# A change to a kernel

A Trainium2 kernel in raw Bass. Each change is traced through the code before it is run; then its result is given, and at the end why.

## The inputs

From the reference program:

~~~python
kernel_name = 'mk_vit_tower_d2_tok_img256_r4_b7e58d'
~~~

The reference program's inputs, by name, type and shape:

~~~text
x: float32 [8, 3, 128, 128]
L0_tok_Wp: float32 [768, 64]
L0_tok_bp: float32 [64]
L0_tok_W1: float32 [2, 64]
L0_tok_b1: float32 [64]
L0_tok_W2: float32 [64, 64]
L0_tok_b2: float32 [64]
L0_attn_gamma: float32 [64]
L0_attn_beta: float32 [64]
L0_attn_Wq: float32 [64, 256]
L0_attn_Wk: float32 [64, 256]
L0_attn_Wv: float32 [64, 256]
L0_attn_Wg: float32 [64, 256]
L0_attn_bg: float32 [256]
L0_attn_Wo: float32 [256, 64]
L0_attn_bo: float32 [64]
L0_ffn_Wr: float32 [64, 64]
L0_ffn_br: float32 [64]
L0_ffn_W1: float32 [64, 64, 128]
L0_ffn_b1: float32 [64, 128]
L0_ffn_W2: float32 [64, 128, 64]
L0_ffn_b2: float32 [64, 64]
L1_attn_W1: float32 [64, 64]
L1_attn_W2: float32 [64, 64]
L1_attn_bias: float32 [64]
L1_attn_memory_weights: float32 [41, 64]
L1_ffn_route_id: int32 [64]
L1_ffn_Wi: float32 [128, 64]
L1_ffn_bi: float32 [128]
L1_ffn_Wr: float32 [2, 16, 128, 128]
L1_ffn_br: float32 [2, 16, 128]
L1_ffn_Ws: float32 [2, 1, 128, 128]
L1_ffn_bs: float32 [2, 1, 128]
L1_ffn_Wo: float32 [64, 128]
L1_ffn_bo: float32 [64]
~~~

## The kernel

This version passes the check below. Parts that the changes do not touch are left out, as marked.

~~~python
from contextlib import ExitStack
import concourse.bass as bass
from concourse import mybir
F32 = mybir.dt.float32
F32R = mybir.dt.float32r
BF16 = mybir.dt.bfloat16
I32 = mybir.dt.int32
U32 = mybir.dt.uint32
ALU = mybir.AluOpType
ACT = mybir.ActivationFunctionType
AX = mybir.AxisListType
P = 128
B, CH, IMG, PATCH = 8, 3, 128, 16
NP = IMG // PATCH
T = NP * NP
N = B * T
J = N // P
TJ = T // J
D = 64
HEADS, HC = 8, 32
E, HID = 64, 128
TAPS = 40
PAIRS = TAPS // 2 + 1
NL, NE = 2, 16
EPS = 1e-5
SCALE = 1.0 / (HC ** 0.5) / (T ** 0.5)
POS = dict(grid=(3, N), pos_w1=(3, D))
EARLY = dict(ident=(P, P), fold=(P, D), pos_w2=(D + 2, D), gamma=(P, 1), beta=(P, 1),
             bg=(P, HEADS), expert_no=(P, E), off_head=(D, D), part_no=(P, 1), bo_row=(P, D))
LATE = dict(route=(P, T), wr=(D + 1, E), b1_t=(HID, E), b2e=(E, D), w2c=(P, D), mw_t=(P, PAIRS + 1), w1c=(D, D),
            bias_row=(P, D), wi_t=(D, HID), bi=(HID, 1), bs=(HID, NL), ws=(HID, NL * HID), br=(NE, NL * HID),
            wo2_t=(HID, D), bo2_row=(P, D))
KB = CH * PATCH * PATCH // P
PAIR_BANKS = (3, 5, 6, 4, 1, 7)
RING = len(PAIR_BANKS)
SUM_PAIR = E // 2 - RING
SUM_BANK = PAIR_BANKS[SUM_PAIR % RING]
PE_PAIRS = 11
HALVES = (slice(0, N // 2), slice(N // 2, N))
X2_BANKS, X3_BANKS, X4_BANKS = (4, 6), (1, 4), (5, 6)
O_BANKS = (7, 6, 1, 4)
WI_BANKS = (1, 4)
FFN_BANKS = (7, 0)
GATE_STEP = 4
TURN_STEP = 3
PEELED = 2
WARM = dict(start=9, embedding=3, norm_0=9, turned_0=4, softmax=1, att_turned=3, gating=1, norm_1=6,
            turned_1=4, norm_2=10, turned_2=2, filter=1, norm_3=2, turned_3=1, layer=4)
def build_tower(nc, I, out):
    with ExitStack() as ctx:
        def sb(name, shape, dt=F32):
            return ctx.enter_context(nc.sbuf_tensor(name, shape, dt))
        def sem(name):
            return ctx.enter_context(nc.semaphore(name))
        bank = [ctx.enter_context(nc.psum_tensor(f"bank{i}", [P, 512], F32)) for i in range(8)]
        gates_dram = nc.dram_tensor("gates_dram", (E, N), F32, kind="Internal")
# ... lines 57 to 59 left out
        def part(tile, table, name):
            at = 0
            for n, (rows, cols) in table.items():
                if n == name:
                    return tile[0:rows, at:at + cols]
                at += cols
        ident = part(early, EARLY, "ident")
# ... lines 67 to 78 left out
        wr = part(late, LATE, "wr")
        b1_t = part(late, LATE, "b1_t")
        b2e = part(late, LATE, "b2e")
# ... lines 82 to 92 left out
        wide = sb("wide", [P, 8 * N])
# ... lines 94 to 100 left out
        h1 = sb("h1", [P, J, D])
# ... lines 102 to 129 left out
        o4 = gexp
        wo_diag = sb("wo_diag", [P, HEADS, J * D])
        x2_one = sb("x2_one", [D + 1, N])
        x_ab = sb("x_ab", [P, 2, N], F32R)
        w1_raw = sb("w1_raw", [P, E // 2, HID])
        w1_hl = sb("w1_hl", [P, E, HID], F32R)
        w2e = sb("w2e", [HID, E, D])
        top8 = sb("top8", [P, J, 8])
        top_i = sb("top_i", [P, J, 8], U32)
# ... lines 139 to 144 left out
        comb = sb("comb", [P, J, E])
        gates_sb = room[:, 0:RING * N].rearrange("p (i n) -> p i n", i=RING)
        c_t = room[0:D, 9 * N:10 * N]
        hb = wide[:, 0:4 * N].rearrange("p (u n) -> p u n", u=4)
        prod = wide[:, 4 * N:6 * N].rearrange("p (i n) -> p i n", i=2)
        half = sb("half", [P, N])
        mw_rel = sb("mw_rel", [P, PAIRS])
# ... lines 152 to 156 left out
        route_f = sb("route_f", [P, NP, B])
        route_x = sb("route_x", [P, N])
        mask_t = sb("mask_t", [NE, N])
        wr_t = w1_raw
        ws_t = sb("ws_t", [HID, NL, HID])
        x4_t = room[0:D, 8 * N:9 * N]
        hf = wide[:, 4 * N:7 * N].rearrange("p (l n) -> p l n", l=NL + 1)
        hm = wide[:, 0:4 * N].rearrange("p (u n) -> p u n", u=4)
        dma = {n: sem("dma_" + n) for n in ("pos", "early", "late", "wp", "qkvg", "wo", "w2e", "wr_t", "gates_out", "out")}
        dma_x = [sem(f"dma_x{k}") for k in range(KB // 2)]
        dma_gates = [sem(f"dma_gates{u}") for u in range(RING)]
        dma_w1 = [sem(f"dma_w1_{k}") for k in range(8)]
        zeroed = sem("zeroed")
        pool_step = sem("pool_step")
        dve_step = sem("dve_step")
# ... lines 172 to 194 left out
        h1_made = sem("h1_made")
        x2_turned = sem("x2_turned")
        x2_kept = sem("x2_kept")
        x_split = sem("x_split")
        x_high = sem("x_high")
        ws_kept = sem("ws_kept")
        wr_summed = sem("wr_summed")
        logit_made = sem("logit_made")
# ... lines 203 to 205 left out
        comb_ready = sem("comb_ready")
        c_turned = sem("c_turned")
        c_kept = sem("c_kept")
        w1_split = sem("w1_split")
        h_made = sem("h_made")
        h_relu = sem("h_relu")
        out_made = sem("out_made")
        prod_ready = sem("prod_ready")
        acc_ready = sem("acc_ready")
        logits_read = sem("logits_read")
# ... lines 216 to 238 left out
        def _(sp):
            sp.dma_start(wp[:, :, :], I["wp"]).then_inc(dma["wp"], 16)
            for k in range(KB // 2):
                sp.dma_start(patches[:, 2 * k:2 * k + 2, :], I["patches"][:, 2 * k:2 * k + 2, :]).then_inc(dma_x[k], 16)
            sp.dma_start(early[:, :], I["early"]).then_inc(dma["early"], 16)
            sp.dma_start(w_qkvg[:, :, :, :], I["qkvg"]).then_inc(dma["qkvg"], 16)
            def load_w1(k):
                if k >= 4:
                    sp.wait_ge(w1_split, k - 3)
                for r in range(2):
                    sp.dma_start(w1_raw[r * D:(r + 1) * D, (k % 4) * 8:(k % 4 + 1) * 8, :],
                                 I["w1"][:, 8 * k:8 * k + 8, :]).then_inc(dma_w1[k], 16)
            for k in range(4):
                load_w1(k)
            sp.dma_start(wo_diag[:, :, :], I["wo_diag"]).then_inc(dma["wo"], 16)
            sp.dma_start(late[:, :], I["late"]).then_inc(dma["late"], 16)
            sp.dma_start(w2e[:, :, :], I["w2e"]).then_inc(dma["w2e"], 16)
            for k in range(4, 8):
                load_w1(k)
            def spread(i, u, used):
                if used is not None:
                    sp.wait_ge(prod_ready, used)
                for r in range(2):
                    sp.dma_start(gates_sb[r * D:(r + 1) * D, u, :],
                                 gates_dram.ap()[bass.ds(i * 2 + r, 1), :].to_broadcast([D, N])).then_inc(dma_gates[u], 16)
            sp.wait_ge(c_kept, 1)
            sp.dma_start(gates_dram.ap(), c_t[:, :]).then_inc(dma["gates_out"], 16)
            sp.wait_ge(dma["gates_out"], 16)
            for i in range(RING):
                spread(i, i, None)
            sp.wait_ge(w1_split, 8)
            sp.dma_start(wr_t[:, :, :], I["wr_t"]).then_inc(dma["wr_t"], 16)
            with sp.Fori(1, E // 2 // RING) as g:
                for u in range(RING):
                    spread(g * RING + u, u, g * RING + (u - RING + 1))
            for i in range(E // 2 // RING * RING, E // 2):
                spread(i, i % RING, i - RING + 1)
            sp.wait_ge(h4_ready, 1)
            sp.dma_start(out, h4[:, :, :]).then_inc(dma["out"], 16)
            sp.wait_ge(dma["out"], 16)
        @block.gpsimd
        def _(pool):
            steps = [0]
            def kept(ins):
                steps[0] += 1
                ins.then_inc(pool_step, 1)
                pool.wait_ge(pool_step, steps[0])
            filled = [0]
            def fill(tile, value):
                filled[0] += 1
                nc.gpsimd.memset(tile, value).then_inc(zeroed, 1)
                pool.wait_ge(zeroed, filled[0])
            fill(zeros[:, :], 0.0)
            fill(pos_hid[D:D + 2, :], 1.0)
            fill(eps[:, 0:1], EPS)
            fill(eps[:, 1:2], EPS * EPS)
            fill(x2_one[D:D + 1, :], 1.0)
            fill(xp[D:P, 0:B], 0.0)
            def split_w1(k):
                es = slice(k * E // 8, (k + 1) * E // 8)
                raw = slice((k % 4) * 8, (k % 4 + 1) * 8)
                pool.wait_ge(dma_w1[k], 32)
                kept(nc.gpsimd.tensor_scalar(w1_hl[:, es, :], w1_raw[:, raw, :], 1.0, 0.0, ALU.mult, ALU.add))
                nc.gpsimd.tensor_tensor(w1_hl[D:P, es, :], w1_raw[D:P, raw, :], w1_hl[D:P, es, :].bitcast(F32),
                                        ALU.subtract).then_inc(w1_split, 1)
                pool.wait_ge(w1_split, k + 1)
            pool.wait_ge(dma["late"], 16)
            kept(nc.gpsimd.tensor_tensor(mw_rel[:, :], mw_t[:, 0:PAIRS], mw_t[:, PAIRS:PAIRS + 1].to_broadcast([P, PAIRS]), ALU.subtract))
            kept(nc.gpsimd.tensor_tensor(wc[:, :, :], mw_rel[:, 0:PE_PAIRS].unsqueeze(2).to_broadcast([P, PE_PAIRS, D]),
                                         w2c.unsqueeze(1).to_broadcast([P, PE_PAIRS, D]), ALU.mult))
            kept(nc.gpsimd.tensor_copy(wc[0:D, 0, :], w1c))
            nc.gpsimd.tensor_tensor(w_total[:, :], mw_t[0:D, PAIRS:PAIRS + 1].to_broadcast([D, D]), w2c[0:D],
                                    ALU.mult).then_inc(wc_ready, 1)
            pool.wait_ge(wc_ready, 1)
            for k in range(8):
                split_w1(k)
            pool.wait_ge(dma["wr_t"], 16)
            pool.wait_ge(ws_kept, 1)
            for q in range(NL * NE // 4):
                ns = slice(4 * q, 4 * q + 4)
                nc.gpsimd.tensor_tensor(wr_t[:, ns, :], wr_t[:, ns, :], ws_t[:, q // (NE // 4), :].unsqueeze(1).to_broadcast([HID, 4, HID]),
                                        ALU.add).then_inc(wr_summed, 1)
                pool.wait_ge(wr_summed, q + 1)
        @block.scalar
        def _(act):
            A = nc.scalar.activation
            def root(n, scale, which):
                act.wait_ge(var_ready, J * (n + 1))
                A(std[:, :], mean_var[:, :, 1], ACT.Sqrt, bias=eps[:, which:which + 1], scale=scale).then_inc(std_ready, 1)
            def load_table(func, k):
                A(table_turn[:, k:k + 1], eps[:, 0:1], func).then_inc(table_step, 1)
            act.dma_start(pos_table[:, :], I["pos"]).then_inc(dma["pos"], 16)
            act.wait_ge(zeroed, 6)
            load_table(ACT.Sqrt, 0)
            act.wait_ge(pos_made, 1)
            A(pos_hid[0:D, :], bank[3][0:D, :], ACT.Relu).then_inc(pos_relu, 1)
            act.wait_ge(emb_made, 1)
            for cols in HALVES:
                A(emb_half[:, cols], bank[0][:, cols], ACT.Copy).then_inc(emb_kept, 1)
            root(0, 1.0 + EPS, 1)
            load_table(ACT.Exp, 1)
            act.wait_ge(x1_turned, 1)
            A(mn_t[:, :, :].rearrange("p q n -> p (q n)"), bank[4][:, 0:2 * P], ACT.Identity, bias=beta, scale=gamma).then_inc(mn_a, 1)
            act.wait_ge(x_norm, 1)
            for h in range(HEADS):
                act.wait_ge(proj_made, 1 + h // 4)
                A(gexp[:, h, :, :].rearrange("p l b -> p (l b)"), bank[6 + h // 4][:, (h % 4) * P:(h % 4 + 1) * P], ACT.Exp,
                  bias=neg_bg[:, h:h + 1], scale=-1.0).then_inc(proj_act, 1)
            for m, dst in enumerate((q4, k4, v4)):
                for r in range(2):
                    act.wait_ge(proj_made, 3 + 2 * m + r)
                    A(dst[:, :, 4 * r:4 * r + 4, :].rearrange("p l h b -> p h l b"),
                      bank[2 * m + r][:, :].rearrange("p (h l b) -> p h l b", h=4, b=B), ACT.Copy).then_inc(proj_act, 1)
            act.wait_ge(sm_bias_ready, 1)
            A(sm_exp[:, :], sm[:, :], ACT.Exp, bias=sm_bias[:, 0:1], scale=SCALE, accum_out=sm_sum[:, 0:1]).then_inc(sm_exp_ready, 1)
            for k in (0, 2):
                act.wait_ge(vt_made, k + 1)
                A(vt[:, 4 * k:4 * k + 4, :].rearrange("p l c -> p (l c)"), bank[1 + k][0:D, :], ACT.Copy).then_inc(vt_act, 1)
            act.wait_ge(table_step, 1)
            load_table(ACT.Sqrt, 0)
            root(1, 1.0, 0)
            act.wait_ge(table_step, 2)
            load_table(ACT.Exp, 1)
            act.wait_ge(x_norm, 2)
            A(h1[:, :, :].rearrange("p j d -> p (j d)"), bank[3][:, 0:J * D], ACT.Copy).then_inc(h1_kept, 1)
            for k, cols in enumerate(HALVES):
                act.wait_ge(x2_turned, k + 1)
                A(x_ab[:, 0, cols], bank[X2_BANKS[k]][:, HALVES[0]], ACT.Copy).then_inc(x_high, 1)
            for k, cols in enumerate(HALVES):
                act.wait_ge(x_split, k + 1)
                A(x2_one[0:D, cols], bank[X2_BANKS[k]][0:D, HALVES[0]], ACT.Copy).then_inc(x2_kept, 1)
            act.wait_ge(dma["late"], 16)
            def relu(e, u, pairs_out):
                act.wait_ge(h_made, e + 1)
                if pairs_out is not None:
                    act.wait_ge(out_made, pairs_out)
                A(hb[:, u, :], bank[(0, 2)[u % 2]][:, :], ACT.Relu, bias=b1_t[:, bass.ds(e, 1)]).then_inc(h_relu, 1)
            for e in range(4 * PEELED):
                if e == GATE_STEP:
                    act.wait_ge(gap_ready, 1)
                    A(gap_exp[:, :], gap[:, :], ACT.Exp).then_inc(gap_exp_ready, 1)
                if e == 2 * TURN_STEP + 1:
                    act.wait_ge(c_turned, 1)
                    A(c_t[:, :], bank[1][0:D, :], ACT.Copy).then_inc(c_kept, 1)
                relu(e, e % 4, e // 2 - 1 if e >= 4 else None)
            with act.Fori(PEELED, E // 4) as g:
                for u in range(4):
                    relu(g * 4 + u, u, g * 2 + (u // 2 - 1))
            act.wait_ge(table_step, 3)
            load_table(ACT.Sqrt, 0)
            root(2, 1.0, 0)
            for k, cols in enumerate(HALVES):
                act.wait_ge(x3_turned, k + 1)
                A(xp[0:D, cols], bank[X3_BANKS[k]][0:D, HALVES[0]], ACT.Copy).then_inc(xp_top, 1)
            act.wait_ge(conv_made, 1)
            for cols in HALVES:
                A(half[:, cols], bank[2][:, cols], ACT.Copy).then_inc(conv_kept, 1)
            root(3, 1.0, 0)
            for k, cols in enumerate(HALVES):
                act.wait_ge(x4_turned, k + 1)
                A(x4_t[:, cols], bank[X4_BANKS[k]][0:D, HALVES[0]], ACT.Copy).then_inc(x4_kept, 1)
            for k, cols in enumerate(HALVES):
                act.wait_ge(ffn_made, k + 1)
                A(hf[:, 0, cols], bank[WI_BANKS[k]][:, cols], ACT.Relu, bias=bi[:, 0:1]).then_inc(ffn_relu, 1)
            for l in range(NL):
                act.wait_ge(hm_used, (l + 1) * NE)
                for cols in HALVES:
                    A(hf[:, l + 1, cols], bank[FFN_BANKS[l]][:, cols], ACT.Relu, bias=bs[:, l:l + 1]).then_inc(ffn_relu, 1)
        @block.vector
        def _(dve):
            V = nc.vector
            steps = [0]
            def count(ins):
                steps[0] += 1
                ins.then_inc(dve_step, 1)
            def settle():
                dve.wait_ge(dve_step, steps[0])
            def kept(ins):
                count(ins)
                settle()
            def res(b):
                return bank[b][:, 0:J * D].rearrange("p (j d) -> p j d", j=J)
            def keep(n, b, bias, dst):
                V.tensor_tensor(dst[:, :, :], res(b), bias.unsqueeze(1).to_broadcast([P, J, D]), ALU.add).then_inc(h_kept, 1)
            def layer_norm(n, src, dst):
                for j in range(J):
                    count(V.bn_stats(stats[:, j, :], src[:, j, :]))
                settle()
                for j in range(J):
                    V.bn_aggr(mean_var[:, j, :], stats[:, j, :]).then_inc(var_ready, 1)
                dve.wait_ge(var_ready, J * (n + 1))
                kept(V.tensor_tensor(centred[:, :, :], src, mean_var[:, :, 0:1].to_broadcast([P, J, D]), ALU.subtract))
                dve.wait_ge(std_ready, n + 1)
                kept(V.reciprocal(rstd[:, :], std[:, :]))
                V.tensor_tensor(dst, centred[:, :, :], rstd[:, :].unsqueeze(2).to_broadcast([P, J, D]), ALU.mult).then_inc(x_norm, 1)
            dve.wait_ge(dma["early"], 16)
            kept(V.tensor_scalar(neg_bg[:, :], bg, -1.0, None, ALU.mult))
            dve.wait_ge(tok_made, 1)
# ... lines 437 to 443 left out
            kept(V.tensor_reduce(sm_max[:, :], sm[:, :], AX.X, ALU.max))
            V.tensor_scalar(sm_bias[:, :], sm_max[:, :], -SCALE, None, ALU.mult).then_inc(sm_bias_ready, 1)
            dve.wait_ge(sm_exp_ready, 1)
            kept(V.reciprocal(sm_rec[:, :], sm_sum[:, :]))
            V.tensor_scalar(att[:, :], sm_exp[:, :], sm_rec[:, 0:1], None, ALU.mult).then_inc(att_ready, 1)
            dve.wait_ge(vt_made, 2)
            V.tensor_copy(vt[:, 4:8, :].rearrange("p l c -> p (l c)"), bank[2][0:D, :]).then_inc(vt_dve, 1)
# ... lines 451 to 454 left out
            for k in range(4):
                dve.wait_ge(o_made, k + 1)
                ls = slice(4 * k, 4 * k + 4)
                V.tensor_tensor(o4[:, :, ls, :], bank[O_BANKS[k]][:, 0:4 * D].rearrange("p (l h b) -> p h l b", h=HEADS, b=B),
                                g4[:, :, ls, :], ALU.mult).then_inc(o_gated, 1)
            dve.wait_ge(h1_made, 1)
            dve.wait_ge(x1_turned, 1)
            layer_norm(1, res(3), xn[:, :, :])
            for k, cols in enumerate(HALVES):
                dve.wait_ge(x_high, k + 1)
                V.tensor_tensor(x_ab[:, 1, cols], bank[X2_BANKS[k]][:, HALVES[0]], x_ab[:, 0, cols].bitcast(F32), ALU.subtract).then_inc(x_split, 1)
            dve.wait_ge(logit_made, 1)
            for j in range(J):
                count(V.max(top8[:, j, :], bank[7][:, j * E:(j + 1) * E]))
            settle()
            V.tensor_tensor(gap[:, :], top8[:, :, 1], top8[:, :, 0], ALU.subtract).then_inc(gap_ready, 1)
            for j in range(J):
                V.max_index(top_i[:, j, :], top8[:, j, :], bank[7][:, j * E:(j + 1) * E]).then_inc(logits_read, 1)
            dve.wait_ge(logits_read, J)
            kept(V.tensor_copy(top_f[:, :, :].rearrange("p k j -> p j k"), top_i[:, :, 0:2]))
            kept(V.tensor_tensor(chosen[:, :, :, :], top_f[:, :, :].unsqueeze(3).to_broadcast([P, 2, J, E]),
# ... lines 476 to 479 left out
            kept(V.tensor_tensor(gate[:, 1, :], gate[:, 0, :], gap_exp[:, :], ALU.mult))
            kept(V.tensor_tensor(chosen[:, :, :, :], chosen[:, :, :, :], gate[:, :, :].unsqueeze(3).to_broadcast([P, 2, J, E]), ALU.mult))
            V.tensor_tensor(comb[:, :, :], chosen[:, 0, :, :], chosen[:, 1, :, :], ALU.add).then_inc(comb_ready, 1)
            dve.wait_ge(dma["late"], 16)
            kept(V.tensor_copy(route_f[:, :, :], route.rearrange("p (b y) -> p y b", b=B)))
            kept(V.tensor_copy(route_x[:, :].rearrange("p (y x b) -> p y x b", y=NP, b=B),
                               route_f[:, :, :].unsqueeze(2).to_broadcast([P, NP, NP, B])))
            V.tensor_scalar(mask_t[:, :], route_x[0:NE, :], part_no, None, ALU.is_equal).then_inc(mask_ready, 1)
            V.tensor_tensor(ws_t[:, :, :], ws.rearrange("p (l o) -> p l o", l=NL), ident.unsqueeze(1).to_broadcast([P, NL, P]),
                            ALU.add).then_inc(ws_kept, 1)
            def gated(i, u, times, k):
                dve.wait_ge(out_made, i + 1)
                dve.wait_ge(dma_gates[u], times * 32)
                V.tensor_tensor(prod[:, k, :], bank[PAIR_BANKS[u]][:, :], gates_sb[:, u, :], ALU.mult).then_inc(prod_ready, 1)
            def summed(i, k):
                dve.wait_ge(prod_ready, i + 1)
                dve.wait_ge(acc_ready, i)
                V.tensor_tensor(half[:, :], half[:, :], prod[:, k, :], ALU.add).then_inc(acc_ready, 1)
            gated(0, 0, 1, 0)
            dve.wait_ge(prod_ready, 1)
            V.tensor_copy(half[:, :], prod[:, 0, :]).then_inc(acc_ready, 1)
            for i in range(1, RING):
                gated(i, i, 1, i % 2)
                summed(i, i % 2)
            with dve.Fori(1, E // 2 // RING) as g:
                for u in range(RING):
                    gated(g * RING + u, u, g + 1, u % 2)
                    summed(g * RING + u, u % 2)
            for i in range(E // 2 // RING * RING, E // 2 - 1):
                gated(i, i % RING, i // RING + 1, i % 2)
                summed(i, i % 2)
            i, u = E // 2 - 1, (E // 2 - 1) % RING
            dve.wait_ge(out_made, i + 1)
            dve.wait_ge(dma_gates[u], (i // RING + 1) * 32)
            for cols in HALVES:
                V.tensor_tensor(prod[:, 1, cols], bank[PAIR_BANKS[u]][:, cols], gates_sb[:, u, cols], ALU.mult).then_inc(prod_ready, 1)
            dve.wait_ge(t3_made, 1)
            layer_norm(2, res(SUM_BANK), xn[:, :, :])
            keep(2, SUM_BANK, bias_row, h2b)
            for k in range(2):
                dve.wait_ge(x3_turned, k + 1)
                V.tensor_copy(xp[D:P, B + k * N // 2:B + (k + 1) * N // 2], bank[X3_BANKS[k]][D:P, HALVES[0]]).then_inc(xp_low, 1)
            dve.wait_ge(xp_top, 2)
            V.tensor_reduce(total[:, :], xp[0:D, 0:N].rearrange("p (t b) -> p b t", b=B), AX.X, ALU.add).then_inc(total_ready, 1)
            dve.wait_ge(wc_ready, 1)
            dve.wait_ge(xp_low, 2)
            for i in range(PE_PAIRS, PAIRS):
                rows, lag, r = P if i < PAIRS - 1 else D, 2 * i * B, i % 2
                sums = x_taps[0:rows, r, lag:N]
                if i < PE_PAIRS + 2:
                    V.tensor_scalar(sums, xp[0:rows, 0:N - lag], mw_rel[0:rows, i:i + 1], None, ALU.mult).then_inc(taps_ready, 1)
                else:
                    dve.wait_ge(taps_ready, i - PE_PAIRS - 1)
                    V.scalar_tensor_tensor(sums, xp[0:rows, 0:N - lag], mw_rel[0:rows, i:i + 1], sums, ALU.mult,
                                           ALU.add).then_inc(taps_ready, 1)
            dve.wait_ge(t4_made, 1)
            layer_norm(3, res(3), xn[:, :, :])
            keep(3, 3, bo2_row, h3b)
            def masked(n, l, e, cols):
                V.scalar_tensor_tensor(hm[:, n % 4, cols], route_x[:, cols], float(e), hf[:, l, cols], ALU.is_equal,
                                       ALU.mult).then_inc(hm_ready, 1)
            for l in range(NL):
                for e in range(NE):
# ... lines 543 to 554 left out
        def _(pe):
            mm = nc.tensor.matmul
            def keep_warm(n, b=5):
                for _ in range(n):
                    mm(bank[b][:, :], zeros[:, 0:P], zeros[:, :], start=True, stop=True)
            def turn(banks, made, copies):
                for j in range(J):
                    for r in range(copies):
                        last = mm(bank[banks[j // 2]][r * D:(r + 1) * D, j % 2 * P:(j % 2 + 1) * P], xn[:, j, :], ident, start=True, stop=True)
                    if j % 2 == 1:
                        last.then_inc(made, 1)
# ... lines 566 to 617 left out
            pe.wait_ge(att_ready, 1)
            nc.tensor.transpose(bank[0][0:D, D:2 * D], att[:, :], ident[0:D, 0:D]).then_inc(att_turned, 1)
            keep_warm(WARM["att_turned"])
            pe.wait_ge(att_t_ready, 1)
            for l in range(TJ):
# ... lines 623 to 625 left out
                if l % 4 == 3:
                    last.then_inc(o_made, 1)
            def open_with(dst, kept_h):
                mm(bank[dst][:, 0:J * D], ident, kept_h[:, :, :].rearrange("p j d -> p (j d)"), start=True, stop=False)
            open_with(3, h0b)
            pe.wait_ge(dma["wo"], 16)
            keep_warm(WARM["gating"])
            pe.wait_ge(o_gated, 4)
# ... lines 634 to 639 left out
            turn(X2_BANKS, x2_turned, 2)
            pe.wait_ge(dma["late"], 16)
            keep_warm(WARM["turned_1"])
            pe.wait_ge(h1_kept, 1)
            pe.wait_ge(x_high, 2)
            def first_layer(e):
                if e % 8 == 0:
                    pe.wait_ge(w1_split, e // 8 + 1)
                if e >= 2:
                    pe.wait_ge(h_relu, e - 1)
                mm(bank[(0, 2)[e % 2]][:, :], w1_hl[:, e, :], x_ab[:, 0, :], start=True, stop=False)
                if e == 0:
                    pe.wait_ge(x_split, 2)
                mm(bank[(0, 2)[e % 2]][:, :], w1_hl[:, e, :], x_ab[:, 1, :], start=False, stop=True).then_inc(h_made, 1)
            def second_layer(i):
                pe.wait_ge(h_relu, 2 * i + 2)
                if i >= RING:
                    pe.wait_ge(prod_ready, i - RING + 1)
                for k in range(2):
                    e = 2 * i + k
                    last = mm(bank[PAIR_BANKS[i % RING]][k * D:(k + 1) * D, :], w2e[:, e, :], hb[:, e % 4, :], start=True, stop=True)
                last.then_inc(out_made, 1)
            pe.wait_ge(dma["w2e"], 16)
            for i in range(E // 2):
                first_layer(2 * i)
                if i == TURN_STEP:
                    pe.wait_ge(comb_ready, 1)
                    for j in range(J):
                        last = nc.tensor.transpose(bank[1][0:D, j * P:(j + 1) * P], comb[:, j, :], ident)
                    last.then_inc(c_turned, 1)
                first_layer(2 * i + 1)
                if i == 0:
                    pe.wait_ge(x2_kept, 2)
                    for j in range(J):
                        last = mm(bank[7][:, j * E:(j + 1) * E], x2_one[:, j * P:(j + 1) * P], wr, start=True, stop=True)
                    last.then_inc(logit_made, 1)
                if i == TURN_STEP + 1:
                    pe.wait_ge(c_kept, 1)
                    pe.wait_ge(logits_read, J)
                if i >= 1:
                    second_layer(i - 1)
                if i == E // 2 - 1:
                    pe.wait_ge(prod_ready, SUM_PAIR + 1)
                    open_with(SUM_BANK, h1)
                    for j in range(J):
                        mm(bank[SUM_BANK][:, j * D:(j + 1) * D], c_t[:, j * P:(j + 1) * P], b2e, start=False, stop=False)
            second_layer(E // 2 - 1)
            def fold_rows(dst, src, last_part, made=None, halves=None, before=0):
                for j in range(J):
                    if halves is not None and j % 2 == 0:
                        pe.wait_ge(halves, before + j // 2 + 1)
                    last = mm(bank[dst][:, j * D:(j + 1) * D], src[:, j * P:(j + 1) * P], fold, start=False, stop=last_part and j == J - 1)
                if last_part:
                    last.then_inc(made, 1)
            pe.wait_ge(acc_ready, E // 2 - 1)
            fold_rows(SUM_BANK, half, False)
            fold_rows(SUM_BANK, prod[:, 1, :], True, t3_made, prod_ready, E // 2 - 1)
# ... lines 697 to 746 left out
def table(names, rows, height=P):
    import numpy as np
    wide = np.zeros((height, sum(c for _, c in names.values())), np.float32)
    at = 0
    for name, (r, c) in names.items():
        wide[0:r, at:at + c] = rows[name]
        at += c
    return wide
def laid_out(x, w):
    import numpy as np
    def twice(a):
        return np.concatenate([a, a])
    def every_row(a, r=P):
        return np.broadcast_to(a.reshape(1, -1), (r, a.size))
    head = np.arange(D) // B
    t = np.arange(N) // B
    last = np.float32(NP - 1)
# ... lines 764 to 801 left out
    return dict(
        pos=table(POS, c, 3), early=table(EARLY, c), late=table(LATE, c),
        patches=patches.transpose(1, 0, 2), wp=w["L0_tok_Wp"].reshape(KB, P, D).transpose(1, 0, 2),
        qkvg=qkvg.reshape(P, 4, HEADS, D), wo_diag=wo.reshape(P, HEADS, J * D),
        w1=w["L0_ffn_W1"].transpose(1, 0, 2), w2e=w["L0_ffn_W2"].transpose(1, 0, 2),
        wr_t=w["L1_ffn_Wr"].transpose(3, 0, 1, 2).reshape(HID, NL * NE, HID))
def kernel(**inputs):
    import numpy as _np
    import concourse.bacc as _bacc
    from concourse import mybir as _mybir
    from concourse.bass_utils import run_bass_kernel_spmd as _run
    nc = _bacc.Bacc("TRN2", target_bir_lowering=False, num_devices=1)
    arrays, aps = {}, {}
    inputs = {name: _np.asarray(a) for name, a in inputs.items()}
    for name, a in laid_out(inputs.pop("x"), inputs).items():
        a = _np.ascontiguousarray(a)
        arrays[f"in_{name}"] = a
        aps[name] = nc.dram_tensor(f"in_{name}", a.shape, _mybir.dt.from_np(a.dtype), kind="ExternalInput").ap()
    out = nc.dram_tensor("out", (P, J, D), F32, kind="ExternalOutput").ap()
    build_tower(nc, aps, out)
    r = _run(nc, [arrays], core_ids=[0])
    return r.results[0]["out"].reshape(TJ, B, J, D).transpose(1, 2, 0, 3).reshape(B, T, D)
~~~

## The check

Each version is built for the chip and then run in the instruction-level simulator with its race detector on. The run must end, and the outputs must be finite and agree with the reference within bounds. A version can fail by a data race, a semaphore race, a deadlock, NaN or inf, wrong values, a read of memory that it has not written, or a refusal by the build. The simulator fills memory that was never written with NaN and refuses most reads of bytes that still belong to an earlier tile. The race detector takes semaphore waits and drains, with what follows from them, as order. Queue order serves between TensorE's matmuls and transposes, except in the row-tile case below; on another engine it does not order a compute instruction's write after an earlier compute instruction's read, whatever the distance. It also counts as data races, when nothing orders them, two engines on one PSUM bank and 32-partition quadrant, reads included; two matmuls from different row tiles of one tiling mode into one bank and quadrant; and two Pool instructions in which different Q7 cores both read or both write the same 16 partitions, the cores being counted from each operand's start partition. A wait on an engine's compute instruction covers its earlier compute instructions. Most reads of SBUF or PSUM bytes last written under another tensor's name are refused, padding included.

## Change 1, to the kernel above

~~~diff
--- before.py
+++ after.py
@@ -31,19 +31,22 @@
             bias_row=(P, D), wi_t=(D, HID), bi=(HID, 1), bs=(HID, NL), ws=(HID, NL * HID), br=(NE, NL * HID),
             wo2_t=(HID, D), bo2_row=(P, D))
 KB = CH * PATCH * PATCH // P
-PAIR_BANKS = (3, 5, 6, 4, 1, 7)
-RING = len(PAIR_BANKS)
-SUM_PAIR = E // 2 - RING
-SUM_BANK = PAIR_BANKS[SUM_PAIR % RING]
+Z_BANKS = (0, 2, 5, 7)
+Y_BANKS = (3, 6, 4, 1)
+QUAD = len(Z_BANKS)
+RING = 6
+LEAD = 4
+HELD = QUAD * LEAD
+SUM_BANK = Z_BANKS[0]
+TURN_PAIR = 3
 PE_PAIRS = 11
 HALVES = (slice(0, N // 2), slice(N // 2, N))
 X2_BANKS, X3_BANKS, X4_BANKS = (4, 6), (1, 4), (5, 6)
 O_BANKS = (7, 6, 1, 4)
 WI_BANKS = (1, 4)
 FFN_BANKS = (7, 0)
-GATE_STEP = 4
-TURN_STEP = 3
-PEELED = 2
+GATE_STEP = 6
+KEEP_STEP = 13
 WARM = dict(start=9, embedding=3, norm_0=9, turned_0=4, softmax=1, att_turned=3, gating=1, norm_1=6,
             turned_1=4, norm_2=10, turned_2=2, filter=1, norm_3=2, turned_3=1, layer=4)
 def build_tower(nc, I, out):
@@ -130,9 +133,9 @@
         o4 = gexp
         wo_diag = sb("wo_diag", [P, HEADS, J * D])
         x2_one = sb("x2_one", [D + 1, N])
-        x_ab = sb("x_ab", [P, 2, N], F32R)
-        w1_raw = sb("w1_raw", [P, E // 2, HID])
-        w1_hl = sb("w1_hl", [P, E, HID], F32R)
+        x2_two = sb("x2_two", [P, N])
+        w1_two = sb("w1_two", [P, E // 2, HID])
+        hb = sb("hb", [HID, HELD, N])
         w2e = sb("w2e", [HID, E, D])
         top8 = sb("top8", [P, J, 8])
         top_i = sb("top_i", [P, J, 8], U32)
@@ -145,7 +148,6 @@
         comb = sb("comb", [P, J, E])
         gates_sb = room[:, 0:RING * N].rearrange("p (i n) -> p i n", i=RING)
         c_t = room[0:D, 9 * N:10 * N]
-        hb = wide[:, 0:4 * N].rearrange("p (u n) -> p u n", u=4)
         prod = wide[:, 4 * N:6 * N].rearrange("p (i n) -> p i n", i=2)
         half = sb("half", [P, N])
         mw_rel = sb("mw_rel", [P, PAIRS])
@@ -157,7 +159,7 @@
         route_f = sb("route_f", [P, NP, B])
         route_x = sb("route_x", [P, N])
         mask_t = sb("mask_t", [NE, N])
-        wr_t = w1_raw
+        wr_t = sb("wr_t", [HID, NL * NE, HID])
         ws_t = sb("ws_t", [HID, NL, HID])
         x4_t = room[0:D, 8 * N:9 * N]
         hf = wide[:, 4 * N:7 * N].rearrange("p (l n) -> p l n", l=NL + 1)
@@ -165,7 +167,7 @@
         dma = {n: sem("dma_" + n) for n in ("pos", "early", "late", "wp", "qkvg", "wo", "w2e", "wr_t", "gates_out", "out")}
         dma_x = [sem(f"dma_x{k}") for k in range(KB // 2)]
         dma_gates = [sem(f"dma_gates{u}") for u in range(RING)]
-        dma_w1 = [sem(f"dma_w1_{k}") for k in range(8)]
+        dma_w1 = [sem(f"dma_w1_{k}") for k in range(4)]
         zeroed = sem("zeroed")
         pool_step = sem("pool_step")
         dve_step = sem("dve_step")
@@ -195,8 +197,7 @@
         h1_made = sem("h1_made")
         x2_turned = sem("x2_turned")
         x2_kept = sem("x2_kept")
-        x_split = sem("x_split")
-        x_high = sem("x_high")
+        x2_copied = sem("x2_copied")
         ws_kept = sem("ws_kept")
         wr_summed = sem("wr_summed")
         logit_made = sem("logit_made")
@@ -206,7 +207,6 @@
         comb_ready = sem("comb_ready")
         c_turned = sem("c_turned")
         c_kept = sem("c_kept")
-        w1_split = sem("w1_split")
         h_made = sem("h_made")
         h_relu = sem("h_relu")
         out_made = sem("out_made")
@@ -242,37 +242,23 @@
                 sp.dma_start(patches[:, 2 * k:2 * k + 2, :], I["patches"][:, 2 * k:2 * k + 2, :]).then_inc(dma_x[k], 16)
             sp.dma_start(early[:, :], I["early"]).then_inc(dma["early"], 16)
             sp.dma_start(w_qkvg[:, :, :, :], I["qkvg"]).then_inc(dma["qkvg"], 16)
-            def load_w1(k):
-                if k >= 4:
-                    sp.wait_ge(w1_split, k - 3)
-                for r in range(2):
-                    sp.dma_start(w1_raw[r * D:(r + 1) * D, (k % 4) * 8:(k % 4 + 1) * 8, :],
-                                 I["w1"][:, 8 * k:8 * k + 8, :]).then_inc(dma_w1[k], 16)
             for k in range(4):
-                load_w1(k)
+                es = slice(8 * k, 8 * k + 8)
+                sp.dma_start(w1_two[:, es, :], I["w1"][:, es, :]).then_inc(dma_w1[k], 16)
             sp.dma_start(wo_diag[:, :, :], I["wo_diag"]).then_inc(dma["wo"], 16)
             sp.dma_start(late[:, :], I["late"]).then_inc(dma["late"], 16)
             sp.dma_start(w2e[:, :, :], I["w2e"]).then_inc(dma["w2e"], 16)
-            for k in range(4, 8):
-                load_w1(k)
-            def spread(i, u, used):
-                if used is not None:
-                    sp.wait_ge(prod_ready, used)
-                for r in range(2):
-                    sp.dma_start(gates_sb[r * D:(r + 1) * D, u, :],
-                                 gates_dram.ap()[bass.ds(i * 2 + r, 1), :].to_broadcast([D, N])).then_inc(dma_gates[u], 16)
+            sp.dma_start(wr_t[:, :, :], I["wr_t"]).then_inc(dma["wr_t"], 16)
             sp.wait_ge(c_kept, 1)
             sp.dma_start(gates_dram.ap(), c_t[:, :]).then_inc(dma["gates_out"], 16)
             sp.wait_ge(dma["gates_out"], 16)
-            for i in range(RING):
-                spread(i, i, None)
-            sp.wait_ge(w1_split, 8)
-            sp.dma_start(wr_t[:, :, :], I["wr_t"]).then_inc(dma["wr_t"], 16)
-            with sp.Fori(1, E // 2 // RING) as g:
-                for u in range(RING):
-                    spread(g * RING + u, u, g * RING + (u - RING + 1))
-            for i in range(E // 2 // RING * RING, E // 2):
-                spread(i, i % RING, i - RING + 1)
+            for i in range(E // 2):
+                u = i % RING
+                if i >= RING:
+                    sp.wait_ge(prod_ready, i - RING + 1)
+                for r in range(2):
+                    sp.dma_start(gates_sb[r * D:(r + 1) * D, u, :],
+                                 gates_dram.ap()[2 * i + r:2 * i + r + 1, :].to_broadcast([D, N])).then_inc(dma_gates[u], 16)
             sp.wait_ge(h4_ready, 1)
             sp.dma_start(out, h4[:, :, :]).then_inc(dma["out"], 16)
             sp.wait_ge(dma["out"], 16)
@@ -294,14 +280,6 @@
             fill(eps[:, 1:2], EPS * EPS)
             fill(x2_one[D:D + 1, :], 1.0)
             fill(xp[D:P, 0:B], 0.0)
-            def split_w1(k):
-                es = slice(k * E // 8, (k + 1) * E // 8)
-                raw = slice((k % 4) * 8, (k % 4 + 1) * 8)
-                pool.wait_ge(dma_w1[k], 32)
-                kept(nc.gpsimd.tensor_scalar(w1_hl[:, es, :], w1_raw[:, raw, :], 1.0, 0.0, ALU.mult, ALU.add))
-                nc.gpsimd.tensor_tensor(w1_hl[D:P, es, :], w1_raw[D:P, raw, :], w1_hl[D:P, es, :].bitcast(F32),
-                                        ALU.subtract).then_inc(w1_split, 1)
-                pool.wait_ge(w1_split, k + 1)
             pool.wait_ge(dma["late"], 16)
             kept(nc.gpsimd.tensor_tensor(mw_rel[:, :], mw_t[:, 0:PAIRS], mw_t[:, PAIRS:PAIRS + 1].to_broadcast([P, PAIRS]), ALU.subtract))
             kept(nc.gpsimd.tensor_tensor(wc[:, :, :], mw_rel[:, 0:PE_PAIRS].unsqueeze(2).to_broadcast([P, PE_PAIRS, D]),
@@ -310,8 +288,6 @@
             nc.gpsimd.tensor_tensor(w_total[:, :], mw_t[0:D, PAIRS:PAIRS + 1].to_broadcast([D, D]), w2c[0:D],
                                     ALU.mult).then_inc(wc_ready, 1)
             pool.wait_ge(wc_ready, 1)
-            for k in range(8):
-                split_w1(k)
             pool.wait_ge(dma["wr_t"], 16)
             pool.wait_ge(ws_kept, 1)
             for q in range(NL * NE // 4):
@@ -363,27 +339,19 @@
             A(h1[:, :, :].rearrange("p j d -> p (j d)"), bank[3][:, 0:J * D], ACT.Copy).then_inc(h1_kept, 1)
             for k, cols in enumerate(HALVES):
                 act.wait_ge(x2_turned, k + 1)
-                A(x_ab[:, 0, cols], bank[X2_BANKS[k]][:, HALVES[0]], ACT.Copy).then_inc(x_high, 1)
-            for k, cols in enumerate(HALVES):
-                act.wait_ge(x_split, k + 1)
-                A(x2_one[0:D, cols], bank[X2_BANKS[k]][0:D, HALVES[0]], ACT.Copy).then_inc(x2_kept, 1)
+                A(x2_two[:, cols], bank[X2_BANKS[k]][:, HALVES[0]], ACT.Copy).then_inc(x2_copied, 1)
             act.wait_ge(dma["late"], 16)
-            def relu(e, u, pairs_out):
-                act.wait_ge(h_made, e + 1)
-                if pairs_out is not None:
-                    act.wait_ge(out_made, pairs_out)
-                A(hb[:, u, :], bank[(0, 2)[u % 2]][:, :], ACT.Relu, bias=b1_t[:, bass.ds(e, 1)]).then_inc(h_relu, 1)
-            for e in range(4 * PEELED):
+            for e in range(E):
                 if e == GATE_STEP:
                     act.wait_ge(gap_ready, 1)
                     A(gap_exp[:, :], gap[:, :], ACT.Exp).then_inc(gap_exp_ready, 1)
-                if e == 2 * TURN_STEP + 1:
+                if e == KEEP_STEP:
                     act.wait_ge(c_turned, 1)
-                    A(c_t[:, :], bank[1][0:D, :], ACT.Copy).then_inc(c_kept, 1)
-                relu(e, e % 4, e // 2 - 1 if e >= 4 else None)
-            with act.Fori(PEELED, E // 4) as g:
-                for u in range(4):
-                    relu(g * 4 + u, u, g * 2 + (u // 2 - 1))
+                    A(c_t[:, :], bank[Y_BANKS[TURN_PAIR]][0:D, :], ACT.Copy).then_inc(c_kept, 1)
+                act.wait_ge(h_made, e // 2 + 1)
+                if e >= HELD:
+                    act.wait_ge(out_made, (e - HELD) // 2 + 1)
+                A(hb[:, e % HELD, :], bank[Z_BANKS[e % QUAD]][:, :], ACT.Relu, bias=b1_t[:, e:e + 1]).then_inc(h_relu, 1)
             act.wait_ge(table_step, 3)
             load_table(ACT.Sqrt, 0)
             root(2, 1.0, 0)
@@ -461,15 +429,15 @@
             dve.wait_ge(x1_turned, 1)
             layer_norm(1, res(3), xn[:, :, :])
             for k, cols in enumerate(HALVES):
-                dve.wait_ge(x_high, k + 1)
-                V.tensor_tensor(x_ab[:, 1, cols], bank[X2_BANKS[k]][:, HALVES[0]], x_ab[:, 0, cols].bitcast(F32), ALU.subtract).then_inc(x_split, 1)
+                dve.wait_ge(x2_copied, k + 1)
+                V.tensor_copy(x2_one[0:D, cols], x2_two[0:D, cols]).then_inc(x2_kept, 1)
             dve.wait_ge(logit_made, 1)
             for j in range(J):
-                count(V.max(top8[:, j, :], bank[7][:, j * E:(j + 1) * E]))
+                count(V.max(top8[:, j, :], bank[Y_BANKS[TURN_PAIR]][:, j * E:(j + 1) * E]))
             settle()
             V.tensor_tensor(gap[:, :], top8[:, :, 1], top8[:, :, 0], ALU.subtract).then_inc(gap_ready, 1)
             for j in range(J):
-                V.max_index(top_i[:, j, :], top8[:, j, :], bank[7][:, j * E:(j + 1) * E]).then_inc(logits_read, 1)
+                V.max_index(top_i[:, j, :], top8[:, j, :], bank[Y_BANKS[TURN_PAIR]][:, j * E:(j + 1) * E]).then_inc(logits_read, 1)
             dve.wait_ge(logits_read, J)
             kept(V.tensor_copy(top_f[:, :, :].rearrange("p k j -> p j k"), top_i[:, :, 0:2]))
             kept(V.tensor_tensor(chosen[:, :, :, :], top_f[:, :, :].unsqueeze(3).to_broadcast([P, 2, J, E]),
@@ -487,32 +455,24 @@
             V.tensor_scalar(mask_t[:, :], route_x[0:NE, :], part_no, None, ALU.is_equal).then_inc(mask_ready, 1)
             V.tensor_tensor(ws_t[:, :, :], ws.rearrange("p (l o) -> p l o", l=NL), ident.unsqueeze(1).to_broadcast([P, NL, P]),
                             ALU.add).then_inc(ws_kept, 1)
-            def gated(i, u, times, k):
+            for i in range(E // 2 - 1):
+                u = i % RING
                 dve.wait_ge(out_made, i + 1)
-                dve.wait_ge(dma_gates[u], times * 32)
-                V.tensor_tensor(prod[:, k, :], bank[PAIR_BANKS[u]][:, :], gates_sb[:, u, :], ALU.mult).then_inc(prod_ready, 1)
-            def summed(i, k):
+                dve.wait_ge(dma_gates[u], (i // RING + 1) * 32)
+                if i >= 2:
+                    dve.wait_ge(acc_ready, i - 1)
+                V.tensor_tensor(prod[:, i % 2, :], bank[Y_BANKS[i % QUAD]][:, :], gates_sb[:, u, :], ALU.mult).then_inc(prod_ready, 1)
                 dve.wait_ge(prod_ready, i + 1)
-                dve.wait_ge(acc_ready, i)
-                V.tensor_tensor(half[:, :], half[:, :], prod[:, k, :], ALU.add).then_inc(acc_ready, 1)
-            gated(0, 0, 1, 0)
-            dve.wait_ge(prod_ready, 1)
-            V.tensor_copy(half[:, :], prod[:, 0, :]).then_inc(acc_ready, 1)
-            for i in range(1, RING):
-                gated(i, i, 1, i % 2)
-                summed(i, i % 2)
-            with dve.Fori(1, E // 2 // RING) as g:
-                for u in range(RING):
-                    gated(g * RING + u, u, g + 1, u % 2)
-                    summed(g * RING + u, u % 2)
-            for i in range(E // 2 // RING * RING, E // 2 - 1):
-                gated(i, i % RING, i // RING + 1, i % 2)
-                summed(i, i % 2)
+                if i == 0:
+                    V.tensor_copy(half[:, :], prod[:, 0, :]).then_inc(acc_ready, 1)
+                else:
+                    dve.wait_ge(acc_ready, i)
+                    V.tensor_tensor(half[:, :], half[:, :], prod[:, i % 2, :], ALU.add).then_inc(acc_ready, 1)
             i, u = E // 2 - 1, (E // 2 - 1) % RING
             dve.wait_ge(out_made, i + 1)
             dve.wait_ge(dma_gates[u], (i // RING + 1) * 32)
             for cols in HALVES:
-                V.tensor_tensor(prod[:, 1, cols], bank[PAIR_BANKS[u]][:, cols], gates_sb[:, u, cols], ALU.mult).then_inc(prod_ready, 1)
+                V.tensor_tensor(prod[:, 1, cols], bank[Y_BANKS[i % QUAD]][:, cols], gates_sb[:, u, cols], ALU.mult).then_inc(prod_ready, 1)
             dve.wait_ge(t3_made, 1)
             layer_norm(2, res(SUM_BANK), xn[:, :, :])
             keep(2, SUM_BANK, bias_row, h2b)
@@ -641,49 +601,47 @@
             pe.wait_ge(dma["late"], 16)
             keep_warm(WARM["turned_1"])
             pe.wait_ge(h1_kept, 1)
-            pe.wait_ge(x_high, 2)
-            def first_layer(e):
-                if e % 8 == 0:
-                    pe.wait_ge(w1_split, e // 8 + 1)
-                if e >= 2:
-                    pe.wait_ge(h_relu, e - 1)
-                mm(bank[(0, 2)[e % 2]][:, :], w1_hl[:, e, :], x_ab[:, 0, :], start=True, stop=False)
-                if e == 0:
-                    pe.wait_ge(x_split, 2)
-                mm(bank[(0, 2)[e % 2]][:, :], w1_hl[:, e, :], x_ab[:, 1, :], start=False, stop=True).then_inc(h_made, 1)
+            pe.wait_ge(x2_copied, 2)
+            def first_layer(q):
+                for i in (2 * q, 2 * q + 1):
+                    if i % 8 == 0:
+                        pe.wait_ge(dma_w1[i // 8], 16)
+                    if q >= 1:
+                        pe.wait_ge(h_relu, 2 * i - QUAD + 2)
+                    for r in range(2):
+                        rows = slice(r * D, (r + 1) * D)
+                        last = mm(bank[Z_BANKS[(2 * i + r) % QUAD]][:, :], w1_two[rows, i, :], x2_two[rows, :], start=True, stop=True)
+                    last.then_inc(h_made, 1)
             def second_layer(i):
                 pe.wait_ge(h_relu, 2 * i + 2)
-                if i >= RING:
-                    pe.wait_ge(prod_ready, i - RING + 1)
+                if i >= QUAD:
+                    pe.wait_ge(prod_ready, i - QUAD + 1)
                 for k in range(2):
                     e = 2 * i + k
-                    last = mm(bank[PAIR_BANKS[i % RING]][k * D:(k + 1) * D, :], w2e[:, e, :], hb[:, e % 4, :], start=True, stop=True)
+                    last = mm(bank[Y_BANKS[i % QUAD]][k * D:(k + 1) * D, :], w2e[:, e, :], hb[:, e % HELD, :], start=True, stop=True)
                 last.then_inc(out_made, 1)
+            first_layer(0)
+            pe.wait_ge(x2_kept, 2)
+            for j in range(J):
+                last = mm(bank[Y_BANKS[TURN_PAIR]][:, j * E:(j + 1) * E], x2_one[:, j * P:(j + 1) * P], wr, start=True, stop=True)
+            last.then_inc(logit_made, 1)
+            for q in range(1, LEAD):
+                first_layer(q)
             pe.wait_ge(dma["w2e"], 16)
             for i in range(E // 2):
-                first_layer(2 * i)
-                if i == TURN_STEP:
+                if i == TURN_PAIR:
                     pe.wait_ge(comb_ready, 1)
                     for j in range(J):
-                        last = nc.tensor.transpose(bank[1][0:D, j * P:(j + 1) * P], comb[:, j, :], ident)
+                        last = nc.tensor.transpose(bank[Y_BANKS[TURN_PAIR]][0:D, j * P:(j + 1) * P], comb[:, j, :], ident)
                     last.then_inc(c_turned, 1)
-                first_layer(2 * i + 1)
-                if i == 0:
-                    pe.wait_ge(x2_kept, 2)
-                    for j in range(J):
-                        last = mm(bank[7][:, j * E:(j + 1) * E], x2_one[:, j * P:(j + 1) * P], wr, start=True, stop=True)
-                    last.then_inc(logit_made, 1)
-                if i == TURN_STEP + 1:
                     pe.wait_ge(c_kept, 1)
-                    pe.wait_ge(logits_read, J)
-                if i >= 1:
-                    second_layer(i - 1)
-                if i == E // 2 - 1:
-                    pe.wait_ge(prod_ready, SUM_PAIR + 1)
-                    open_with(SUM_BANK, h1)
-                    for j in range(J):
-                        mm(bank[SUM_BANK][:, j * D:(j + 1) * D], c_t[:, j * P:(j + 1) * P], b2e, start=False, stop=False)
-            second_layer(E // 2 - 1)
+                second_layer(i)
+                if i % 2 == 1 and i // 2 + LEAD < E // QUAD:
+                    first_layer(i // 2 + LEAD)
+            pe.wait_ge(h_relu, E - QUAD + 1)
+            open_with(SUM_BANK, h1)
+            for j in range(J):
+                mm(bank[SUM_BANK][:, j * D:(j + 1) * D], c_t[:, j * P:(j + 1) * P], b2e, start=False, stop=False)
             def fold_rows(dst, src, last_part, made=None, halves=None, before=0):
                 for j in range(J):
                     if halves is not None and j % 2 == 0:
@@ -803,7 +761,7 @@
         pos=table(POS, c, 3), early=table(EARLY, c), late=table(LATE, c),
         patches=patches.transpose(1, 0, 2), wp=w["L0_tok_Wp"].reshape(KB, P, D).transpose(1, 0, 2),
         qkvg=qkvg.reshape(P, 4, HEADS, D), wo_diag=wo.reshape(P, HEADS, J * D),
-        w1=w["L0_ffn_W1"].transpose(1, 0, 2), w2e=w["L0_ffn_W2"].transpose(1, 0, 2),
+        w1=w["L0_ffn_W1"].reshape(E // 2, 2, D, HID).transpose(1, 2, 0, 3).reshape(P, E // 2, HID), w2e=w["L0_ffn_W2"].transpose(1, 0, 2),
         wr_t=w["L1_ffn_Wr"].transpose(3, 0, 1, 2).reshape(HID, NL * NE, HID))
 def kernel(**inputs):
     import numpy as _np
~~~

### Trace

1. Diff, hunk by hunk.
 - Constants: `Z_BANKS = (0, 2, 5, 7)`, `Y_BANKS = (3, 6, 4, 1)`, QUAD 4, RING 6, LEAD 4, HELD 16, SUM_BANK 0, TURN_PAIR 3, GATE_STEP 6, KEEP_STEP 13.
 - Tensors: `x_ab`, `w1_raw`, `w1_hl` go. `x2_two`, `w1_two`, a separate `hb` of 16 slots and a separate `wr_t` come.
 - Semaphores: four `dma_w1`; `x2_copied` replaces `x_high` and `x_split`; `w1_split` goes.
 - SP: one load per `w1` block, `wr_t` loaded early, gate spreading unrolled.
 - Pool: `split_w1` removed.
 - ACT: copies into `x2_two`; one unrolled relu loop over 64 experts, with the gate exp at e=6 and the `c_t` copy at e=13.
 - DVE: `x2_one` from `x2_two`; logits in bank 1; unrolled product and sum loop.
 - PE: `first_layer(q)` makes four experts in two row tiles; logits after q=0; combine transpose at pair 3; the sum opens bank 0 at the end.
 - Host: `w1` packed as expert pairs over 128 partitions.

2. Space. Growth per partition: hb 16·512·4 = 32768, x2_two 2048, wr_t 32·128·4 = 16384, w1_two 16384, together 67584. Removed: w1_raw 16384, w1_hl 64·128·4 = 32768, x_ab 4096, together 53248. The net is +14336 bytes. `room` and many other tensors are declared in left-out lines, so the total cannot be formed, and no finding rests on it.

3. Layout of `w1`. The reshape `(E // 2, 2, D, HID)` transposed by (1, 2, 0, 3) places expert 2i+r at partitions r·64 to r·64+63, column i. `w1_two[rows, i, :]` with r then selects expert 2i+r. `x2_two` takes all 128 rows of banks 4 and 6, into which `turn(X2_BANKS, x2_turned, 2)` put two copies. Stationary and moving operands both start at partition 0 or 64, are both F32, and the output is 512 fp32 columns, exactly one bank. Legal and numerically sound.

4. Do two row tiles meet in one bank? Expert 2i uses `Z_BANKS[(2 * i) % 4]`, bank 0 or 5, always from rows 0 to 63. Expert 2i+1 uses bank 2 or 7, always from rows 64 to 127. Within the layer a bank keeps its row tile. Earlier PE work reached these banks before `pe.wait_ge(x2_copied, 2)`; ACT's copies follow `x2_turned`, whose PE instruction covers all earlier ones. The warm matmuls after that turn go to bank 5 in full 128-row mode, not another row tile of the 64-row mode. `h_made` rides on the r=1 matmul only, and a wait on it covers r=0: the Trainium skill's TensorE page says matmuls complete in program order, even across tiles.

5. Is the new DVE read written first? `V.tensor_copy(x2_one[0:D, cols], x2_two[0:D, cols])` waits `x2_copied` k+1, and ACT's k-th copy fills those columns. PE waits `x2_kept` 2 before using `x2_one`; row 64 is Pool's `fill(x2_one[D:D + 1, :], 1.0)`. The bias row is covered through ACT's `zeroed` 6 wait, ahead of its copies.

6. Bank 1 holds logits, then the combine transpose, then pair 3. The transpose waits `comb_ready`; the DVE work behind that follows `dve.wait_ge(logits_read, J)`, so logits are read out. Pair 3 follows `pe.wait_ge(c_kept, 1)`. Bank users are separated, provided each wait can be met. For pairs 0 to 2, banks 3, 6 and 4 are released by `h1_kept` and `x2_copied`; the DVE norm reads of bank 3 precede the `x_norm` that the turn uses.

7. Reuse of Z banks. `pe.wait_ge(h_relu, 2 * i - QUAD + 2)` at i=2 (q=1) asks for 2: relus 0 and 1 done, the old contents of banks 0 and 2. At i=3 it asks for 4. The protection is exact: experts 2i-4 and 2i-3 must be read, which means a count of 2i-2.

8. First PE trips. `first_layer(0)` issues pairs 0 and 1, experts 0 to 3. Logits are issued after `x2_kept`. q=1 asks for h_relu 2 and 4; q=2 for 6 and 8; q=3, with i=6 and 7, for 10 and 12. ACT at e=6 waits `gap_ready`, which DVE reaches after `logit_made`, already issued. Relus 0 to 11 use `h_made` up to 6, met by q=0 to 2. So q=3 gets its 12 and issues pairs 6 and 7, making `h_made` 8. No cycle up to here.

9. Can ACT reach e=13? Relu 12 needs `h_made` 7, present, and has no `out_made` wait because `e >= HELD` is false. It raises h_relu to 13. At e=13 the code first runs
 `act.wait_ge(c_turned, 1)`
 and only afterwards waits `h_made` and performs relu 13. Until `c_turned` arrives, h_relu stays at 13.

10. When does PE raise `c_turned`? Only in `if i == TURN_PAIR:`, i=3. Trips before it: i=0, `second_layer(0)` asks h_relu 2. i=1, `second_layer(1)` asks h_relu 4, then `if i % 2 == 1 and i // 2 + LEAD < E // QUAD:` is 0 + 4 < 16, true, so `first_layer(4)` runs. Its pairs are 8 and 9. At i=8, `dma_w1[1]` is met by its load, then the h_relu wait is 2·8 - 4 + 2 = 14.

11. Is 14 obtainable by another route? `h_relu` is incremented in the printed code only by the activation at the end of ACT's loop, one per expert, so 14 means relus 0 to 13. Relu 13 stands behind `c_turned`. `c_turned` stands behind trip i=3 of PE, which stands behind `first_layer(4)`, which stands behind h_relu 14. PE and ACT each run their stream in program order and neither wait has an alternative increment. The cycle is closed: PE holds at 13 < 14, ACT at 0 < 1. Timing has no influence.

12. Check of the off-by-one: would the bank rule alone need less? Expert 16 reuses bank 0, last read by relu 12, count 13. The wait is for the whole pair, since expert 17 reuses bank 2 from relu 13. The printed wait is 14 before either matmul, so the stop is real.

13. Remaining places, briefly. SP waits `c_kept`, also never raised once the cycle forms. `hb` reuse at e=16 asks `out_made` 1, satisfiable alone. For second_layer(4) the wait is `prod_ready` 1, which needs gates from `c_kept`; sound if reached. Gate slot u at i=6 waits `prod_ready` 1, and DVE waits 64 on its semaphore after two rounds of 32, consistent. `prod` slot reuse has `acc_ready` i-1. The sum in bank 0 waits h_relu 61, so relu 60, the last read of bank 0, is finished. No loss in these.

14. Weighing. Row tiles, layout and bank hand-overs closed in steps 3 to 7. The allocator total remains open, and a refusal there would come earlier, but nothing printed shows it. The certain fault is the cycle of step 11, present on every schedule, met at PE's pair 8 before any gate product or output. The forecast is that the run never ends: PE waits for h_relu 14 while ACT waits for c_turned 1.

Verdict before the run: it deadlocks (chance of passing: 3 in 100).

### Result

The version deadlocked.

~~~text
DeadlockException: Deadlock detected!
simulate(): machine quiescent with 43 timeline(s) still parked — deadlock:
  core 0 I-1182: parked on SemWait { wait: SyncWait { sync_type: semaphore, id: 163, ant_name: Some("h_relu"), wait_mode: sem_ge_imm, wait_value: Some(14), wait_reg: None }, receive_overhead_ns: 29 }
  core 0 I-1559: parked on SemWait { wait: SyncWait { sync_type: semaphore, id: 96, ant_name: Some("barrier_Pool_Activation_PE_DVE_SP_gather"), wait_mode: sem_ge_imm, wait_value: Some(4), wait_reg: None }, receive_overhead_ns: 8 }
  core 0 I-295: parked on SemWait { wait: SyncWait { sync_type: semaphore, id: 160, ant_name: Some("c_turned"), wait_mode: sem_ge_imm, wait_value: Some(1), wait_reg: None }, receive_overhead_ns: 8 }
[cut]
~~~

## Trying a fix

Step 11 found this fault: I-1182 is parked on `h_relu` 14, I-295 on `c_turned` 1; I-1559 is a barrier, and the rest is cut. `first_layer(4)` needs 16 relus before pair 3's transpose, so `KEEP_STEP = 13` is too early and must become 16.

~~~diff
--- before.py
+++ after.py
@@ -47,5 +47,5 @@
 FFN_BANKS = (7, 0)
 GATE_STEP = 6
-KEEP_STEP = 13
+KEEP_STEP = 16
 WARM = dict(start=9, embedding=3, norm_0=9, turned_0=4, softmax=1, att_turned=3, gating=1, norm_1=6,
             turned_1=4, norm_2=10, turned_2=2, filter=1, norm_3=2, turned_3=1, layer=4)
~~~

Relus 0 to 15 need only `h_made` 8, so `first_layer(4)` gets its counts 14 and 16 and PE reaches `c_turned`. After the copy, relus 16 to 19 have `h_made` 10 and `out_made` 2, and later trips follow suit. The message came from simulation, so the space total was accepted. The remaining risk is a race or stale bank in unprinted tail lines, now that the sum sits in bank 0. It weighs little. Chance of passing: 86 in 100.

The patched version passed the check.

The run confirms that the ring is gone and the bounds hold; the patched version was not run on a chip. The patch cures the fault and keeps the design. "must become 16" is false: 16 is the smallest value, and 17 to 20 also break this ring. "need only `h_made` 8" leaves out `gap_ready` at e = 6. It gives up copying `c_t` three relus earlier. Moving `first_layer(4)` behind pair 3's transpose is another place.

## Why change 1 failed

The rule comes from the code: each engine runs its own stream in order, and each of these counts has no other source. A wait in one loop closes no ring if the engine that answers it can get there on increments that do not themselves stand behind that wait.

The earlier passing kernel also had ACT wait for the transpose, at e = 7, after relus 0 to 6. PE needed a relu count of at most 5 before it, so no cycle formed.

A chip would hang too (not run): its engines have separate in-order streams joined by semaphores, and the cycle depends on no timing.

The trace in hindsight. The real cause was found. Steps 9 to 11 decided it. Step 12 rightly rules out that the wait's arithmetic alone was off, since expert 17 reuses the bank read by relu 13. The open doubt of step 2, the space total formed from left-out declarations, is settled for the builder: the failing version reached simulation, and the patched version passed with the same tensors. The hand-overs closed in steps 4 to 7 and 13 had no fault reported by the passing run. No second fault was named.

To carry over. When a software pipeline's lead is lengthened, and one engine's loop waits for an event that another raises at a fixed trip, check every wait the raising engine meets before that trip against what can be signalled, by the waiting engine or by others, without passing the waiting engine's wait.
